# A change to a kernel

A Trainium2 kernel in Tile. Each change is traced through the code before it is run; then its result is given, and at the end why.

## The inputs

The reference program's inputs, by name, type and shape:

~~~text
L0_attn_hidden_states: float32 [8, 2048, 256]
L0_attn_W_in: float32 [256, 1288]
L0_attn_conv_w: float32 [768, 4]
L0_attn_conv_b: float32 [768]
L0_attn_dt_bias: float32 [8]
L0_attn_A_log: float32 [8]
L0_attn_D: float32 [8]
L0_attn_norm_w: float32 [512]
L0_attn_W_out: float32 [512, 256]
L0_ffn_gate_w: float32 [256, 8]
L0_ffn_gate_b: float32 [8]
L0_ffn_expert_w: float32 [8, 256, 256]
L0_ffn_expert_b: float32 [8, 256]
L0_c: float32 [8, 256]
L0_wmod: float32 [256, 1536]
~~~

## The kernel

This version passes the check below.

~~~python
import heapq
from contextlib import ExitStack
import concourse.bass as bass
import concourse.tile as tile
from concourse import mybir
from concourse.bass import ts
from concourse.masks import make_identity, make_upper_triangular
from concourse._compat import with_exitstack
F32 = mybir.dt.float32
AF = mybir.ActivationFunctionType
ALU = mybir.AluOpType
AX = mybir.AxisListType
P = 128
D_STATE = 128
D_CONV = 4
HEADDIM = 64
THRESHOLD = 0.1
EPS = 1e-5
GATE_MIN = 0.25
@with_exitstack
def kernel_body(
    ctx: ExitStack,
    tc: tile.TileContext,
    x: bass.AP,
    w_in: bass.AP,
    conv_w: bass.AP,
    conv_b: bass.AP,
    dt_bias: bass.AP,
    a_log: bass.AP,
    d_skip: bass.AP,
    norm_w: bass.AP,
    w_out: bass.AP,
    gate_w: bass.AP,
    gate_b: bass.AP,
    expert_w: bass.AP,
    expert_b: bass.AP,
    cond: bass.AP,
    wmod: bass.AP,
    out: bass.AP,
):
    nc = tc.nc
    B, L, DM = x.shape
    NPROJ = w_in.shape[1]
    DI = w_out.shape[0]
    NH = dt_bias.shape[0]
    NE = gate_w.shape[1]
    CD = conv_w.shape[0]
    KD = DM // P
    MI = DI // P
    MC = CD // P
    MB, MCC = MI, MI + 1
    T = 512
    NC = T // P
    NSB = L // T
    HALO = D_CONV - 1
    QD = P // NC
    assert NH <= QD and NH == 2 * MI and D_STATE == P and L % T == 0 and DI == NH * HEADDIM and DI <= 512 and CD == DI + 2 * P
    n_names = [0]
    def new(pool, shape, tag, bufs=None):
        n_names[0] += 1
        kw = {} if bufs is None else {"bufs": bufs}
        return pool.tile(shape, F32, tag=tag, name=f"{tag}_{n_names[0]}", **kw)
    const = ctx.enter_context(tc.tile_pool(name="const", bufs=1))
    psum = ctx.enter_context(tc.tile_pool(name="psum", bufs=1, space=bass.MemoryType.PSUM))
    N_BANKS = 8
    MOST = {"ex": 3, "pj": 2, "y": 2, "m": 4}
    ident = new(const, [P, P], "ident")
    make_identity(nc, ident)
    upper = new(const, [P, P], "upper")
    make_upper_triangular(nc, upper, val=1.0, diag=True)
    ones = new(const, [P, P], "ones")
    nc.gpsimd.memset(ones, 1.0)
    neg_half = new(const, [P, NC], "neg_half")
    nc.gpsimd.memset(neg_half, -0.5)
    io = ctx.enter_context(tc.tile_pool(name="io", bufs=5))
    pb = ctx.enter_context(tc.tile_pool(name="per_batch", bufs=2))
    blk = ctx.enter_context(tc.tile_pool(name="block", bufs=2))
    chk = ctx.enter_context(tc.tile_pool(name="chunk", bufs=2))
    sml = ctx.enter_context(tc.tile_pool(name="small", bufs=2))
    dram = ctx.enter_context(tc.tile_pool(name="dram", bufs=2, space=bass.MemoryType.DRAM))
    order = [(b, s) for b in range(B) for s in range(NSB)]
    def load(b, s):
        xt = new(io, [P, NC, DM], "xt")
        nc.sync.dma_start(out=xt, in_=x[b, ts(s, T), :].rearrange("(c p) d -> p c d", p=P))
        return xt
    def columns(dst, src, first, count):
        nc.sync.dma_start(
            out=dst, in_=src[:, first : first + count].rearrange("(k p) n -> p k n", p=P)
        )
    cond_sb = new(sml, [B, DM], "cond_sb", bufs=1)
    nc.scalar.dma_start(out=cond_sb, in_=cond)
    nc.scalar.activation(cond_sb, cond_sb, AF.Silu)
    wpp = [new(blk, [P, KD, T], "ht1") for _ in range(2)]
    w_in_sb = new(const, [P, KD, NPROJ], "w_in_sb")
    wgate = new(const, [P, KD, 2, DM], "wgate")
    wo_n = new(const, [P, MI, DM], "wo_n")
    we_sb = new(const, [P, KD, NE, DM], "we_sb")
    conv_w_sb = new(const, [P, MC, D_CONV], "conv_w_sb")
    conv_b_sb = new(const, [P, MC], "conv_b_sb")
    norm_sb = new(const, [P, MI], "norm_sb")
    gate_w_sb = new(const, [P, KD, QD], "gate_w_sb")
    nc.gpsimd.memset(gate_w_sb, 0.0)
    d_ch = new(const, [P, MI], "d_ch")
    eb_sb = new(const, [P, NC, DM], "eb_sb")
    nc.gpsimd.memset(eb_sb, 0.0)
    heads = {name: new(const, [P, 1], name) for name in ("dt_bias", "a_log")}
    for t in heads.values():
        nc.gpsimd.memset(t, 0.0)
    heads["gate_b"] = new(const, [P, NE], "gate_b")
    w_dt = new(const, [P, KD, QD], "w_dt")
    nc.gpsimd.memset(w_dt, 0.0)
    a_pos = new(const, [P, 1], "a_pos")
    columns(wpp[0], wmod, 0, 2 * DM)
    first_x = load(0, 0)
    columns(w_in_sb[:, :, DI:], w_in, DI, NPROJ - DI)
    with nc.allow_non_contiguous_dma(reason="small vectors, an element or a few per partition"):
        nc.sync.dma_start(out=conv_w_sb, in_=conv_w.rearrange("(m p) k -> p m k", p=P))
        nc.sync.dma_start(out=conv_b_sb, in_=conv_b.rearrange("(m p) -> p m", p=P))
        columns(w_in_sb[:, :, :DI], w_in, 0, DI)
        for name, v in (("dt_bias", dt_bias), ("a_log", a_log)):
            for c in range(NC):
                nc.sync.dma_start(
                    out=heads[name][c * QD : c * QD + NH, :], in_=v.unsqueeze(1)
                )
        for q in range(2):
            nc.sync.dma_start(
                out=d_ch[ts(q, HEADDIM), :],
                in_=d_skip.rearrange("(m q) -> q m", q=2)[q].partition_broadcast(HEADDIM),
            )
        second_x = load(*order[1])
        nc.sync.dma_start(out=norm_sb, in_=norm_w.rearrange("(m p) -> p m", p=P))
        nc.sync.dma_start(out=wo_n, in_=w_out.rearrange("(m p) o -> p m o", p=P))
        for g, part in enumerate((2, 5)):
            columns(wgate[:, :, g, :], wmod, part * DM, DM)
        columns(wpp[1], wmod, 3 * DM, 2 * DM)
        nc.sync.dma_start(
            out=gate_w_sb[:, :, :NE], in_=gate_w.rearrange("(k p) e -> p k e", p=P)
        )
    nc.sync.dma_start(out=heads["gate_b"], in_=gate_b.partition_broadcast(P))
    def expert_weights():
        for c in range(NC):
            nc.sync.dma_start(out=eb_sb[c * QD : c * QD + NE, c, :], in_=expert_b)
        for e in range(NE):
            nc.sync.dma_start(
                out=we_sb[:, :, e, :], in_=expert_w[e].rearrange("(k p) o -> p k o", p=P)
            )
            yield 2.0
    def head_weights():
        nc.gpsimd.tensor_copy(w_dt[:, :, :NH], w_in_sb[:, :, DI + CD : NPROJ])
        nc.scalar.activation(a_pos, heads["a_log"], AF.Exp)
        yield
    events, clock, n_events = [], [0.0], [0]
    def at(time, stage):
        heapq.heappush(events, (time, n_events[0], stage))
        n_events[0] += 1
    def after(delay, stage):
        at(clock[0] + delay, stage)
    def run():
        while events:
            clock[0], _, stage = heapq.heappop(events)
            delay = next(stage, None)
            if delay is not None:
                after(delay, stage)
    free_at, holder = [-1e9 + i for i in range(N_BANKS)], [None] * N_BANKS
    bank_of = {}
    def take(use, count=1):
        while True:
            now = clock[0]
            idle = sorted((t, i) for i, t in enumerate(free_at) if t <= now)
            held = sum(h == use and t > now for h, t in zip(holder, free_at))
            if len(idle) >= count and held + count <= MOST[use]:
                break
            yield 0.2
        got = []
        for _, i in idle[:count]:
            free_at[i], holder[i] = 1e9, use
            got.append(new(psum, [P, 512], f"bank{i}"))
            bank_of[got[-1].tensor.name] = i
        return got[0] if count == 1 else got
    def give(ps):
        free_at[bank_of.pop(ps.tensor.name)] = clock[0] + READ_TIME
    def until(d, *steps):
        while any(step not in d for step in steps):
            yield 0.2
    info = [{} for _ in order]
    gated, carry = {}, {}
    def per_head(t):
        return t.unsqueeze(2).to_broadcast([P, NH, HEADDIM])
    def by_head(t):
        return t.rearrange("p (h d) -> p h d", d=HEADDIM)
    def over(t):
        return t.unsqueeze(2).to_broadcast([P, NC, NE])
    def fetch(n):
        info[n]["x"] = (first_x, second_x)[n] if n < 2 else load(*order[n])
        yield
    mod_pp = new(const, [P, 4, KD, B], "mod_pp")
    ct = new(const, [P, KD, B], "ct")
    def condition():
        for k in range(KD):
            ps = yield from take("m")
            nc.tensor.transpose(ps[:, :B], cond_sb[:, ts(k, P)], ident[:B, :B])
            nc.vector.tensor_copy(ct[:, k, :], ps[:, :B])
            give(ps)
        yield from modulation(0)
    def modulation(half):
        ps = yield from take("m")
        for n in range(2):
            for d in range(KD):
                for k in range(KD):
                    nc.tensor.matmul(
                        ps[:, ts(n * KD + d, B)], wpp[half][:, k, n * DM + d * P :][:, :P],
                        ct[:, k, :], start=(k == 0), stop=(k == KD - 1),
                    )
        for n in range(2):
            nc.vector.tensor_scalar(
                mod_pp[:, 2 * half + n], ps[:, ts(n, KD * B)].rearrange("p (d b) -> p d b", b=B),
                float(n), None, ALU.add,
            )
        give(ps)
    def output_weights():
        for m in range(MI):
            nc.gpsimd.tensor_scalar(
                wo_n[:, m, :], wo_n[:, m, :], norm_sb[:, m : m + 1], None, ALU.mult
            )
        yield
    def batch_gates(b):
        rows = new(pb, [P, KD, P], "rows", bufs=1)
        nc.vector.tensor_copy(rows, ct[:, :, b : b + 1].to_broadcast([P, KD, P]))
        yield 1.0
        ps = yield from take("m")
        for k in range(KD):
            nc.tensor.matmul(
                ps, rows[:, k, :], wgate[:, k].rearrange("p g n -> p (g n)"),
                start=(k == 0), stop=(k == KD - 1),
            )
        yield 2.5
        sign = new(pb, [P, 2 * DM], "sign", bufs=1)
        gates = new(pb, [P, 2, DM], "gates")
        gf = gates.rearrange("p g n -> p (g n)")
        nc.vector.tensor_scalar(sign, ps, 0.0, 2.0, ALU.is_ge, ALU.mult)
        nc.vector.tensor_scalar(gf, ps, -1.0, None, ALU.mult)
        nc.vector.scalar_tensor_tensor(gf, ps, GATE_MIN, gf, ALU.max, ALU.max)
        nc.vector.scalar_tensor_tensor(gf, sign, -1.0, gf, ALU.add, ALU.mult)
        give(ps)
        yield 3.0
        wo = new(pb, [P, MI, DM], "wo")
        nc.gpsimd.tensor_mul(wo, wo_n, gates[:, 0:1, :].to_broadcast([P, MI, DM]))
        gated[b] = wo, gates[:, 1:2, :]
    def inv_sqrt(res, src, scale):
        n = res.shape[1]
        nc.gpsimd.tensor_scalar(res, src, scale, EPS, ALU.mult, ALU.add)
        nc.gpsimd.tensor_tensor(res, res, neg_half[:, :n], ALU.pow)
    def statistics(src, mv, c):
        stats = new(sml, [P, 6], "stats")
        nc.vector.bn_stats(stats, src[:, c, :])
        nc.vector.bn_aggr(mv[:, c, :], stats)
    def modulated(src, mv, b, half, keep):
        rstd = new(sml, [P, NC], "rstd")
        inv_sqrt(rstd, mv[:, :, 1], 1.0)
        yield 3.0
        shift = new(sml, [P, NC], "shift")
        nc.vector.scalar_tensor_tensor(shift, mv[:, :, 0], -1.0, rstd, ALU.mult, ALU.mult)
        yield 1.5
        xn = new(blk, [P, NC, DM], "xn", bufs=1)
        for c in range(NC):
            nc.scalar.activation(
                xn[:, c, :], src[:, c, :], AF.Identity,
                bias=shift[:, c : c + 1], scale=rstd[:, c : c + 1],
            )
            yield 0.6
        yield 6.0
        ht = new(blk, [P, KD, T], f"ht{half}", bufs=1 + half)
        for d in range(KD):
            ps = yield from take("m")
            for c in range(NC):
                nc.tensor.transpose(ps[:, ts(c, P)], xn[:, c, ts(d, P)], ident)
            yield 1.0
            nc.scalar.activation(
                ht[:, d, :], ps, AF.Identity,
                bias=mod_pp[:, 2 * half, d, b : b + 1],
                scale=mod_pp[:, 2 * half + 1, d, b : b + 1],
            )
            give(ps)
            yield 0.8
        yield 1.0
        keep["ht", half] = ht
    def first_norm(n):
        b, s = order[n]
        d = info[n]
        yield from until(d, "x")
        mv = new(sml, [P, NC, 2], "mv0")
        for c in range(NC):
            statistics(d["x"], mv, c)
            yield 0.6
        yield from modulated(d["x"], mv, b, 0, d)
    def conv(n, m, ps):
        acc = info[n]["xbc"][:, m, :]
        nc.scalar.activation(
            acc, ps, AF.Identity,
            bias=conv_b_sb[:, m : m + 1], scale=conv_w_sb[:, m, HALO : HALO + 1],
        )
        nc.scalar.copy(info[n]["halo"][:, m, :], ps[:, T - HALO :])
        yield 1.1
        for k in range(HALO):
            ahead = HALO - k
            nc.vector.scalar_tensor_tensor(
                acc[:, ahead:], ps[:, : T - ahead], conv_w_sb[:, m, k : k + 1], acc[:, ahead:],
                ALU.mult, ALU.add,
            )
            if k == HALO - 1:
                give(ps)
                info[n]["conv", m] = True
            yield 0.75
    def conv_ahead(n):
        if order[n][1] == 0:
            return
        halo = info[n - 1]["halo"]
        def taps(k):
            return conv_w_sb[:, :, k : k + 1].to_broadcast([P, MC, HALO - k])
        fix = info[n]["fix"] = new(blk, [P, MC, HALO], "fix")
        nc.gpsimd.tensor_mul(fix, halo, taps(0))
        for k in range(1, HALO):
            part = new(sml, [P, MC, HALO], "fix_part")[:, :, : HALO - k]
            nc.gpsimd.tensor_mul(part, halo[:, :, k:], taps(k))
            nc.gpsimd.tensor_add(fix[:, :, : HALO - k], fix[:, :, : HALO - k], part)
            yield 0.8
        info[n]["fixed"] = True
    def project_xbc(n):
        d = info[n]
        yield from until(d, ("ht", 0))
        ht = d["ht", 0]
        after(5.0, conv_ahead(n))
        d["halo"] = new(blk, [P, MC, HALO], "halo")
        d["xbc"] = new(blk, [P, MC, T], "xbc")
        for m in range(MC):
            ps = yield from take("pj")
            for k in range(KD):
                nc.tensor.matmul(
                    ps, w_in_sb[:, k, DI + m * P : DI + (m + 1) * P], ht[:, k, :],
                    start=(k == 0), stop=(k == KD - 1),
                )
            after(2.0, conv(n, m, ps))
            if m == 0:
                after(1.9, steps_of_time(n))
            yield XBC_STEP
    def silu_xbc(n):
        d = info[n]
        yield from until(d, *(("conv", m) for m in range(MC)))
        xbc = d["xbc"]
        if order[n][1] > 0:
            yield from until(d, "fixed")
            nc.vector.tensor_add(xbc[:, :, :HALO], xbc[:, :, :HALO], info[n]["fix"])
            yield 0.4
        for m in range(0, MC, 2):
            nc.scalar.activation(xbc[:, m : m + 2, :], xbc[:, m : m + 2, :], AF.Silu)
            yield 2.0
        d["xbc_silu"] = True
    def silu_z(n, m, ps):
        nc.scalar.activation(info[n]["zs"][:, m, :], ps, AF.Silu)
        info[n]["z_silu", m] = True
        give(ps)
        yield
    def project_z(n):
        d = info[n]
        yield from until(d, "xbc")
        ht = d["ht", 0]
        d["zs"] = new(blk, [P, MI, T], "zs")
        for m in range(MI):
            ps = yield from take("pj")
            for k in range(KD):
                nc.tensor.matmul(
                    ps, w_in_sb[:, k, ts(m, P)], ht[:, k, :],
                    start=(k == 0), stop=(k == KD - 1),
                )
            after(2.2, silu_z(n, m, ps))
            yield Z_STEP
    def steps_of_time(n):
        d = info[n]
        ht = d["ht", 0]
        dt_ps = yield from take("m")
        for k in range(KD):
            for c in range(NC):
                nc.tensor.matmul(
                    dt_ps[ts(c, QD), :P], w_dt[:, k, :], ht[:, k, ts(c, P)],
                    start=(k == 0), stop=(k == KD - 1), skip_group_check=True,
                )
        yield 1.0
        dtv = new(sml, [P, P], "dtv", bufs=1)
        e = new(sml, [P, P], "sp_e", bufs=1)
        u = new(sml, [P, P], "sp_u", bufs=1)
        ln = new(sml, [P, P], "sp_l", bufs=1)
        dt = new(sml, [P, P], "dt", bufs=1)
        nc.vector.tensor_scalar(dtv, dt_ps[:, :P], heads["dt_bias"], None, ALU.add)
        give(dt_ps)
        nc.vector.scalar_tensor_tensor(e, dtv, -1.0, dtv, ALU.mult, ALU.min)
        yield 0.6
        nc.scalar.activation(e, e, AF.Exp)
        yield 0.5
        nc.vector.tensor_scalar(u, e, 1.0, None, ALU.add)
        yield 0.3
        nc.scalar.activation(ln, u, AF.Ln)
        yield 1.8
        nc.vector.scalar_tensor_tensor(u, u, 1.0, e, ALU.subtract, ALU.subtract)
        nc.vector.scalar_tensor_tensor(dt, dtv, 0.0, ln, ALU.max, ALU.add)
        nc.vector.tensor_sub(dt, dt, u)
        cs = new(sml, [P, P], "cs", bufs=1)
        nc.vector.tensor_scalar(u, dt, a_pos, None, ALU.mult)
        nc.vector.tensor_tensor_scan(cs, ones, u, 0.0, ALU.mult, ALU.add)
        whole = new(sml, [P, 1], "whole")
        nc.vector.tensor_scalar(whole, cs[:, P - 1 : P], -1.0, None, ALU.mult)
        yield 4.0
        d["cs_d"] = new(dram, [P, P], "cs_d")
        nc.sync.dma_start(out=d["cs_d"], in_=cs)
        nc.scalar.activation(e, cs, AF.Exp, bias=whole)
        yield 7.0
        t_ps = yield from take("m")
        for i, t in enumerate((dt, cs, e)):
            nc.tensor.transpose(t_ps[:, ts(i, P)], t, ident)
        yield 1.0
        tok_major = d["tok"] = new(sml, [P, 3, NC, NH], "tok_major", bufs=3)
        turned = t_ps[:, : 3 * P].rearrange("p (n c q) -> p n c q", n=3, q=QD)
        for i, sign in enumerate((1.0, -1.0, 1.0)):
            nc.vector.tensor_scalar(
                tok_major[:, i], turned[:, i, :, :NH], sign, None, ALU.mult
            )
        give(t_ps)
    def spread(n, c):
        yield from until(info[n], "cs_d")
        wide = info[n]["wide", c] = new(chk, [P, NH, P], "wide")
        nc.sync.dma_start(
            out=wide, in_=info[n]["cs_d"][c * QD : c * QD + NH, :].partition_broadcast(P)
        )
        yield
    def within(n, c):
        d = info[n]
        yield from until(d, "tok", ("wide", c))
        xbc, tok_major, wide = d["xbc"], d["tok"], d["wide", c]
        tok = ts(c, P)
        bt, ct_ = xbc[:, MB, tok], xbc[:, MCC, tok]
        w = new(chk, [P, NH, P], "w", bufs=3)
        for h in range(NH):
            nc.scalar.activation(
                w[:, h, :], wide[:, h, :], AF.Relu, bias=tok_major[:, 1, c, h : h + 1]
            )
            if h % 4 == 3:
                yield 1.6
        yield from until(d, "xbc_silu")
        x_ps, b_ps = yield from take("m", 2)
        for m in range(MI):
            nc.tensor.transpose(x_ps[:, ts(m, P)], xbc[:, m, tok], ident)
        nc.tensor.transpose(b_ps[:, :P], bt, ident)
        nc.tensor.matmul(b_ps[:, P : 2 * P], bt, ct_, start=True, stop=True)
        nc.scalar.activation(wide, wide, AF.Exp, scale=-1.0)
        nc.scalar.activation(w, w, AF.Exp, scale=-1.0)
        yield 1.2
        xdt = new(chk, [P, DI], "xdt", bufs=3)
        nc.vector.tensor_tensor(
            by_head(xdt), by_head(x_ps[:, :DI]), per_head(tok_major[:, 0, c, :]), ALU.mult
        )
        sm = new(chk, [P, P], "sm")
        nc.vector.tensor_mul(sm, b_ps[:, P : 2 * P], upper)
        bm = new(chk, [P, P], "bm")
        nc.vector.tensor_copy(bm, b_ps[:, :P])
        give(x_ps)
        give(b_ps)
        last = s_of(n) == NSB - 1 and c == NC - 1
        yield 1.0
        if not last:
            xdec = new(chk, [P, DI], "xdec", bufs=1)
            nc.gpsimd.tensor_tensor(
                by_head(xdec), by_head(xdt), per_head(tok_major[:, 2, c, :]), ALU.mult
            )
        yield 0.6
        nc.vector.tensor_tensor(w, w, sm[:, None, :].to_broadcast([P, NH, P]), ALU.mult)
        yield 1.8
        cw = new(chk, [P, NH, P], "cw", bufs=3)
        nc.gpsimd.tensor_tensor(cw, wide, ct_[:, None, :].to_broadcast([P, NH, P]), ALU.mult)
        yield 2.0
        if c > 0:
            yield from until(d, ("state", c - 1))
        elif s_of(n) > 0:
            yield from until(info[n - 1], ("state", NC - 1))
        yield 3.5
        state = carry.get("state") if (s_of(n), c) != (0, 0) else None
        if not last:
            st_ps = yield from take("m")
            nc.tensor.matmul(st_ps[:, :DI], bm, xdec, start=True, stop=True)
            behind = new(blk, [P, DI], "state", bufs=4)
            if state is not None:
                nc.gpsimd.tensor_tensor(
                    by_head(behind), by_head(state), per_head(wide[:, :, P - 1]), ALU.mult
                )
            carry["state"] = behind
        d["state", c] = True
        d["parts", c] = [(xdt, w)] if state is None else [(xdt, w), (state, cw)]
        yield 1.5
        if not last:
            if state is None:
                nc.vector.tensor_copy(behind, st_ps[:, :DI])
            else:
                nc.vector.tensor_add(behind, st_ps[:, :DI], behind)
            give(st_ps)
        if c % 2:
            yield 1.5
            yield from outputs(n, c - 1)
    def outputs(n, first):
        d = info[n]
        xbc, g = d["xbc"], d["zs"]
        pair = yield from take("y", 2)
        for j, y_ps in enumerate(pair):
            parts = d["parts", first + j]
            for i, (lhs, rhs) in enumerate(parts):
                for h in range(NH):
                    m, q = divmod(h, 2)
                    nc.tensor.matmul(
                        y_ps[ts(q, HEADDIM), ts(m, P)], lhs[:, ts(h, HEADDIM)], rhs[:, h, :],
                        start=(i == 0 and m == 0), stop=(i == len(parts) - 1),
                        skip_group_check=True,
                    )
        yield from until(d, *(("z_silu", m) for m in range(MI)))
        for j, y_ps in enumerate(pair):
            c = first + j
            tok = ts(c, P)
            yield 1.4
            y = y_ps.rearrange("p (m t) -> p m t", m=MI)
            for m in range(MI):
                nc.vector.scalar_tensor_tensor(
                    y[:, m, :], xbc[:, m, tok], d_ch[:, m : m + 1], y[:, m, :],
                    ALU.mult, ALU.add,
                )
            nc.vector.tensor_tensor(g[:, :, tok], y, g[:, :, tok], ALU.mult)
            give(y_ps)
            yield 1.8
            if c == 0:
                d["sqs"] = new(sml, [P, NC, P], "sqs", bufs=1)
            sq = new(chk, [P, MI, P], "sq", bufs=1)
            nc.scalar.activation(sq, g[:, :, tok], AF.Square)
            yield 0.8
            nc.gpsimd.tensor_add(sq[:, 0:2, :], sq[:, 0:2, :], sq[:, 2:4, :])
            nc.gpsimd.tensor_add(d["sqs"][:, c, :], sq[:, 0, :], sq[:, 1, :])
            d["y", c] = True
    def s_of(n):
        return order[n][1]
    def output(n):
        b, s = order[n]
        d = info[n]
        yield from until(d, *(("y", c) for c in range(NC)))
        wo = gated[b][0]
        yield 5.0
        s_ps = yield from take("m")
        for c in range(NC):
            nc.tensor.transpose(s_ps[:, ts(c, P)], d["sqs"][:, c, :], ident)
        yield 1.2
        ms = new(sml, [P, NC], "ms")
        nc.vector.tensor_reduce(ms, s_ps.rearrange("p (c t) -> p c t", c=NC), AX.X, ALU.add)
        give(s_ps)
        yield 0.9
        rs = new(sml, [P, NC], "rs")
        inv_sqrt(rs, ms, 1.0 / DI)
        yield 1.0
        d["mv"] = new(sml, [P, NC, 2], "mv1")
        for c in range(NC):
            o_ps = yield from take("m")
            for m in range(MI):
                nc.tensor.matmul(
                    o_ps[:, :DM], d["zs"][:, m, ts(c, P)], wo[:, m, :],
                    start=(m == 0), stop=(m == MI - 1),
                )
            after(2.2, residual(n, c, o_ps, rs))
            yield OUT_STEP
    def residual(n, c, o_ps, rs):
        x1 = info[n]["x"]
        nc.vector.scalar_tensor_tensor(
            x1[:, c, :], o_ps[:, :DM], rs[:, c : c + 1], x1[:, c, :], ALU.mult, ALU.add
        )
        give(o_ps)
        statistics(x1, info[n]["mv"], c)
        info[n]["x1", c] = True
        yield
    def gate_weights(n):
        b, s = order[n]
        d = info[n]
        yield from until(d, *(("x1", c) for c in range(NC)))
        yield from modulated(d["x"], d["mv"], b, 1, d)
        ht = d["ht", 1]
        yield 4.0
        lg_ps = yield from take("m")
        for k in range(KD):
            for c in range(NC):
                nc.tensor.matmul(
                    lg_ps[ts(c, QD), :P], gate_w_sb[:, k, :], ht[:, k, ts(c, P)],
                    start=(k == 0), stop=(k == KD - 1), skip_group_check=True,
                )
        yield 1.2
        head = new(sml, [P, P], "head", bufs=1)
        nc.scalar.copy(head, lg_ps[:, :P])
        yield 3.5
        nc.tensor.transpose(lg_ps[:, P : 2 * P], head, ident)
        yield 1.0
        lg = new(sml, [P, NC, NE], "lg")
        red = new(sml, [P, NC], "red")
        wsum = new(sml, [P, NC], "wsum")
        nc.vector.tensor_add(
            lg,
            lg_ps[:, P : 2 * P].rearrange("p (c q) -> p c q", q=QD)[:, :, :NE],
            heads["gate_b"][:, None, :].to_broadcast([P, NC, NE]),
        )
        give(lg_ps)
        nc.vector.tensor_reduce(red, lg, AX.X, ALU.max)
        nc.vector.tensor_sub(lg, lg, over(red))
        yield 1.5
        nc.scalar.activation(lg, lg, AF.Exp)
        yield 1.2
        nc.vector.tensor_reduce(red, lg, AX.X, ALU.add)
        nc.vector.reciprocal(red, red)
        nc.vector.tensor_mul(lg, lg, over(red))
        wt = d["wt"] = new(sml, [P, NC, QD], "wt")
        nc.gpsimd.memset(wt[:, :, NE:], 0.0)
        w = wt[:, :, :NE]
        nc.vector.scalar_tensor_tensor(w, lg, THRESHOLD, lg, ALU.is_ge, ALU.mult)
        nc.vector.tensor_reduce(wsum, w, AX.X, ALU.add)
        nc.vector.scalar_tensor_tensor(wsum, wsum, 0.0, wsum, ALU.is_equal, ALU.add)
        nc.vector.reciprocal(wsum, wsum)
        nc.vector.tensor_mul(w, w, over(wsum))
        yield 8.0
        wt_ps = yield from take("m")
        nc.tensor.transpose(wt_ps[:, :P], wt.rearrange("p c q -> p (c q)"), ident)
        yield 1.0
        d["wtt"] = new(sml, [P, P], "wtt")
        nc.scalar.copy(d["wtt"], wt_ps[:, :P])
        give(wt_ps)
    def weighted(n, c, e, ps, res):
        wt = info[n]["wt"]
        per = 512 // DM
        for q in range(per):
            nc.vector.scalar_tensor_tensor(
                res, ps[:, ts(q, DM)], wt[:, c, e + q : e + q + 1], res, ALU.mult, ALU.add
            )
            if q == per - 1:
                give(ps)
            yield 0.5
        if e + per == NE:
            b, s = order[n]
            nc.gpsimd.tensor_mul(res, res, gated[b][1][:, 0, :])
            x1 = info[n]["x"]
            nc.gpsimd.tensor_add(x1[:, c, :], x1[:, c, :], res)
            if c == NC - 1:
                yield 1.5
                nc.sync.dma_start(
                    out=out[b, ts(s, T), :].rearrange("(c p) d -> p c d", p=P), in_=x1
                )
    def experts(n):
        d = info[n]
        yield from until(d, "wtt")
        ht, wtt = d["ht", 1], d["wtt"]
        per = 512 // DM
        res = new(blk, [P, NC, DM], "res")
        half = P // 2
        pair = yield from take("m", 2)
        for j in range(2):
            for q, b_ps in enumerate(pair):
                rows = ts(q, half)
                nc.tensor.matmul(
                    b_ps[:, ts(j, DM)], wtt[rows, :], eb_sb[rows, 2 * q + j, :],
                    start=True, stop=True,
                )
        yield 1.2
        for q, b_ps in enumerate(pair):
            nc.scalar.copy(res[:, 2 * q : 2 * q + 2, :].rearrange("p c o -> p (c o)"), b_ps)
            give(b_ps)
            yield 0.6
        for c in range(NC):
            for e in range(0, NE, per):
                ps = yield from take("ex")
                for k in range(KD):
                    nc.tensor.matmul(
                        ps, ht[:, k, ts(c, P)],
                        we_sb[:, k, e : e + per, :].rearrange("p e o -> p (e o)"),
                        start=(k == 0), stop=(k == KD - 1),
                    )
                after(2.2, weighted(n, c, e, ps, res[:, c, :]))
                yield PERIOD / NC / (NE // per)
    READ_TIME = 4.5
    PERIOD, XBC_STEP, Z_STEP, OUT_STEP = 70.0, 6.0, 3.5, 4.4
    STARTS = (
        (fetch, -20.0), (first_norm, -9.0), (project_xbc, 11.5), (project_z, 42.0),
        (silu_xbc, 47.5), (output, 128.0), (gate_weights, 156.0), (experts, 198.0),
    )
    at(-30.0, condition())
    at(12.0, head_weights())
    at(60.0, expert_weights())
    at(20.0, output_weights())
    at(30.0, modulation(1))
    for n in range(len(order)):
        start = n * PERIOD
        for stage, delay in STARTS:
            at(start + delay, stage(n))
        if order[n][1] == 0:
            at(start + 40.0, batch_gates(order[n][0]))
        for c in range(NC):
            at(start + c * PERIOD / NC + 44.0, spread(n, c))
            at(start + c * PERIOD / NC + 54.0, within(n, c))
    run()
_INS = [
    "L0_attn_hidden_states", "L0_attn_W_in", "L0_attn_conv_w", "L0_attn_conv_b",
    "L0_attn_dt_bias", "L0_attn_A_log", "L0_attn_D", "L0_attn_norm_w", "L0_attn_W_out",
    "L0_ffn_gate_w", "L0_ffn_gate_b", "L0_ffn_expert_w", "L0_ffn_expert_b", "L0_c", "L0_wmod",
]
def kernel(**inputs):
    import numpy as _np
    import concourse.bacc as _bacc
    import concourse.tile as _tile
    from concourse import mybir as _mybir
    from concourse.bass_utils import run_bass_kernel_spmd as _run
    nc = _bacc.Bacc("TRN2", target_bir_lowering=False, num_devices=1)
    arrays, args = {}, []
    for name in _INS:
        a = _np.ascontiguousarray(inputs[name])
        arrays[f"in_{name}_dram"] = a
        args.append(
            nc.dram_tensor(
                f"in_{name}_dram", a.shape, _mybir.dt.from_np(a.dtype), kind="ExternalInput"
            ).ap()
        )
    shape = inputs[_INS[0]].shape
    args.append(nc.dram_tensor("out_0_dram", shape, F32, kind="ExternalOutput").ap())
    with _tile.TileContext(nc) as tc:
        kernel_body(tc, *args)
    r = _run(nc, [arrays], core_ids=[0])
    return r.results[0]["out_0_dram"]
~~~

## The check

Each version is built for the chip and then run in the instruction-level simulator with its race detector on. The run must end, and the outputs must be finite and agree with the reference within bounds. A version can fail by a data race, a semaphore race, a deadlock, NaN or inf, wrong values, a read of memory that it has not written, or a refusal by the build. The simulator fills memory that was never written with NaN and refuses most reads of bytes that still belong to an earlier tile. Tile gives a tile its slot at its first write; tiles of one tag take their slots in the order in which the code first writes them, while other ready work may be reordered; a deadlock over slots is found when the kernel is built.

## Change 1, to the kernel above

~~~diff
--- before.py
+++ after.py
@@ -419,10 +419,7 @@
         yield 1.0
         tok_major = d["tok"] = new(sml, [P, 3, NC, NH], "tok_major", bufs=3)
         turned = t_ps[:, : 3 * P].rearrange("p (n c q) -> p n c q", n=3, q=QD)
-        for i, sign in enumerate((1.0, -1.0, 1.0)):
-            nc.vector.tensor_scalar(
-                tok_major[:, i], turned[:, i, :, :NH], sign, None, ALU.mult
-            )
+        nc.vector.tensor_copy(tok_major, turned[:, :, :, :NH])
         give(t_ps)
     def spread(n, c):
         yield from until(info[n], "cs_d")
@@ -440,7 +437,7 @@
         w = new(chk, [P, NH, P], "w", bufs=3)
         for h in range(NH):
             nc.scalar.activation(
-                w[:, h, :], wide[:, h, :], AF.Relu, bias=tok_major[:, 1, c, h : h + 1]
+                w[:, h, :], wide[:, h, :], AF.Exp, bias=tok_major[:, 1, c, h : h + 1], scale=-1.0
             )
             if h % 4 == 3:
                 yield 1.6
@@ -451,7 +448,6 @@
         nc.tensor.transpose(b_ps[:, :P], bt, ident)
         nc.tensor.matmul(b_ps[:, P : 2 * P], bt, ct_, start=True, stop=True)
         nc.scalar.activation(wide, wide, AF.Exp, scale=-1.0)
-        nc.scalar.activation(w, w, AF.Exp, scale=-1.0)
         yield 1.2
         xdt = new(chk, [P, DI], "xdt", bufs=3)
         nc.vector.tensor_tensor(
@@ -471,7 +467,9 @@
                 by_head(xdec), by_head(xdt), per_head(tok_major[:, 2, c, :]), ALU.mult
             )
         yield 0.6
-        nc.vector.tensor_tensor(w, w, sm[:, None, :].to_broadcast([P, NH, P]), ALU.mult)
+        nc.vector.scalar_tensor_tensor(
+            w, w, 1.0, sm[:, None, :].to_broadcast([P, NH, P]), ALU.min, ALU.mult
+        )
         yield 1.8
         cw = new(chk, [P, NH, P], "cw", bufs=3)
         nc.gpsimd.tensor_tensor(cw, wide, ct_[:, None, :].to_broadcast([P, NH, P]), ALU.mult)
~~~

### Trace

1. Hunks in diff order.
 - `steps_of_time`: three `nc.vector.tensor_scalar` writes with signs 1, -1, 1 become one `tensor_copy(tok_major, turned[:, :, :, :NH])`. It touches tag `tok_major` (3 slots) and PSUM bank tile `t_ps`.
 - `within`, head loop: `AF.Relu` becomes `AF.Exp` with `scale=-1.0`, and the bias is the same slice `tok_major[:, 1, c, h]`. It touches `w` and reads `wide`.
 - `within`: the whole-tile `activation(w, w, AF.Exp, scale=-1.0)` is removed.
 - `within`: `tensor_tensor(w, w, sm, mult)` becomes `scalar_tensor_tensor(w, w, 1.0, sm, min, mult)`.

2. Copy shapes. With T = 512, NC = 4 and QD = 32. `t_ps[:, :384]` rearranges to [128, 3, 4, 32], and the slice gives [128, 3, 4, NH], which is exactly the shape of `tok_major`. For n = 0, c = 0 it reads columns 0..NH-1; for n = 1, c = 2 it starts at 128 + 64 = 192; for n = 2, c = 3 it starts at 256 + 96 = 352. All lie inside the 384 columns that the three transposes wrote. Steps 128 and 32 are regular, so (n, c) is a run of 12 blocks at step 32. There is one PSUM input, fp32, and the output is in SBUF, which VectorE may do.

3. Does a second reader of plane 1 still expect -cs? Plane 0 is read by `per_head(tok_major[:, 0, c, :])` for `xdt`, and plane 2 by `xdec`. Both had sign 1.0 before, so they keep their values. Plane 1 is read only by the changed activation. The sign flip therefore has one consumer, and that consumer changed with it.

4. Algebra. The partition is source token j, and `wide[j, h, t]` is cs_t. Before, the Relu gave max(cs_t - cs_j, 0) and the Exp gave exp(-max(cs_t - cs_j, 0)). Now ACTIVATE computes func(scale * in + bias), as the Trainium skill's ScalarE page states, so w = exp(cs_j - cs_t), and the later `ALU.min` with 1.0 gives min(exp(cs_j - cs_t), 1). These are equal because exp is monotone. At j = t the argument is 0: the DRAM copy and the transpose both carry the same `cs`. At j = 0, t = 127 the argument is cs_0 - cs_127, at most 0. At j = 127, t = 0 it is positive, clamped to 1, then multiplied by the zero of `upper` inside `sm`.

5. Can the positive side overflow before the clamp? `cs` is a 128-term sum of softplus(dt) * exp(a_log). A difference above about 88.7 makes fp32 exp infinite. The printed lines do not bound `a_log` or `dt_bias`, so inf in the lower triangle of `w` is plausible. Its next reader is the changed line: in0 = w, op0 = min with 1.0, so inf becomes 1.0 before the mult by 0. The product inf * 0, which would be NaN, never forms, since min is applied first. No matmul sees `w` before that: `d["parts", c]` is filled after it. An output NaN is thus closed. What remains is a checker that stops on an inf written to an intermediate; the stated check asks for finite outputs, and whether intermediates are tested is not printed.

6. Does anything else read the raw `w`? The readers are only `outputs`, through `rhs[:, h, :]`, and the changed multiply. No other reader exists between.

7. Order on `wide`. The NH head activations read `wide`; later `activation(wide, wide, AF.Exp, scale=-1.0)` overwrites it on the same engine. The old Relu had the same write-after-read pair, and Tile tracks it per tile. The removed activation was a read and write of `w` alone; the multiply now depends directly on the head activations, an edge from ScalarE to VectorE that Tile derives from the tile accesses. No manual wait disappears.

8. Operands and slots. `scalar_tensor_tensor` has two SBUF inputs, both starting at partition 0, plus an immediate; the broadcast `sm` view is the same as before. In-place `w` has identical input and output patterns. The first write of `w` is still the head loop, so slot order for `w` (3), `wide` (2) and `tok_major` (3) is unchanged. No tile grows, and no `yield` or `take` moved, so bank accounting is unaltered.

9. Weighing. Structure, ordering and values hold. The riskiest new access is the unmasked `AF.Exp` into `w`, whose possible inf is closed by `w, w, 1.0, ..., ALU.min, ALU.mult`. The forecast is a pass, with the remaining risk being an intermediate inf caught at the Exp.

Verdict before the run: it passes the check (chance of passing: 66 in 100).

### Result

The version produced NaN or inf.

~~~text
NonfiniteError: dt.float32@wide_66_310_set+768:[[1024, 128], [1, 128]]_acted has 1481 nonfinite elements, 9.039306640625%
~~~

## Trying a fix

Step 5 named this fault as its remaining risk. `wide_66_310` at +768 with row step 1024 is head 6 of NH = 8, and 1481 of 16384 values (9.039306640625%) left `AF.Exp` nonfinite. The argument needs a bound before Exp; `ALU.min` comes too late.

~~~diff
--- before.py
+++ after.py
@@ -436,7 +436,10 @@
         bt, ct_ = xbc[:, MB, tok], xbc[:, MCC, tok]
         w = new(chk, [P, NH, P], "w", bufs=3)
+        nc.vector.tensor_tensor(
+            w, wide, tok_major[:, 1, c, :].unsqueeze(2).to_broadcast([P, NH, P]), ALU.max
+        )
         for h in range(NH):
             nc.scalar.activation(
-                w[:, h, :], wide[:, h, :], AF.Exp, bias=tok_major[:, 1, c, h : h + 1], scale=-1.0
+                w[:, h, :], w[:, h, :], AF.Exp, bias=tok_major[:, 1, c, h : h + 1], scale=-1.0
             )
             if h % 4 == 3:
~~~

`w` first holds max(cs_t, cs_j), so the Exp argument cs_j - max(cs_t, cs_j) never exceeds 0 and the result stays within about 1. At and above the diagonal the value is unchanged. The later min becomes harmless. `w` keeps its three slots and its order of first writes; the new risk is one more VectorE instruction waiting for `wide` and for a `w` slot, which adds no cycle of dependencies. Chance of passing: 90 in 100.

The patched version passed the check.

The run confirms that the bounded argument keeps every `AF.Exp` result into `w` finite and that the slots still build; the patched version was not run on a chip. This cures the fault that the check stopped on; the values of `w` after the multiplication are meant to be the same as those that the later min already gave. The change keeps its single copy and its single ScalarE pass over `w`, but VectorE gains a full-tile `ALU.max` and the head activations wait for it. The `ALU.min` with 1.0 is left over and could go.

## Why change 1 failed

The deciding rule comes from the check, which lists NaN or inf among the failures. The message names the result of one head's activation, so that result has to be finite, not only what later instructions make of it. Before the change, `AF.Relu` stood in front of the exponential, so the Exp took max(cs_t - cs_j, 0) with `scale=-1.0` and could return at most 1.

On a chip, not run, the later min with 1.0 would turn inf or any large finite value into 1.0 before the multiplication by zero, so likely only the checker objects.

The trace in hindsight. Step 5 found the overflow and the inf in `w`, and it was right that the min closes a NaN in the output. It left open whether intermediates are tested. The check asks for finite outputs, but it also lists "NaN or inf" among the failures without limiting that to outputs, and this should have weighed more.

Step 9 went wrong: it called the possible inf closed by an instruction that runs after the `AF.Exp`, and forecast a pass. A later min protects the product, not the activation's own result.

The size of `cs` was not printed, but the code gave a hint: it sums softplus times exp(a_log) over 128 tokens, so growth of about 0.7 per token already passes 88.7 across a chunk. Steps 3 and 4 hold: plane 1 has one consumer, and the clamped values are equal.

To carry over. When a clamp is moved from before an exponential to after it, bound the exponential's largest unclamped argument over the whole tile, including entries a mask will zero. Equal final values do not help where the check stops on an inf on the way.
